# Two residual graph layers: factored attention, then gated kernel mixing over channels

A Trainium2 kernel in raw Bass, and a series of changes to it. Each change is traced through the code, then its result is given.

Five engine programs run over B batches, and each pass finishes the second layer of batch `b` while the first layer of batch `c = after(b, 1)` and the normalisation of batch `a = after(b, 2)` are started between its steps. The tensor engine does the products into eight PSUM banks, in most cases with each operand split into a high and a low part; the scalar engine makes the high copies and the exponentials, and the vector engine makes the low parts, statistics and row scales. Pool computes powers, pair sums and the first residual, and the sync engine loads `xt` and stores `x1`, both with two buffers chosen by batch parity. All order between engines comes from counting semaphores, mostly one per produced value, whose wait counts in the loop are linear in the batch number `b.n` or in `b.half`. The loop runs two batches per trip, and on the four compute engines the last two batches are issued after it with the work on batches past the end switched off.

## The inputs

The reference program's inputs, by name, type and shape:

~~~text
x: float32 [32, 256, 512]
adj: float32 [256, 256]
L0_gnn_wq: float32 [256]
L0_gnn_wk: float32 [256]
L0_gnn_bm: float32 [256]
L1_gnn_W_lang: float32 [512, 512]
L1_gnn_W_grav: float32 [512, 512]
L1_gnn_W_V: float32 [512, 512]
L1_gnn_W_O: float32 [512, 512]
L1_gnn_gate_logit: float32 []
L1_gnn_log_sigma: float32 []
~~~

## The kernel

This version passes the check below.

~~~python
from collections import namedtuple
from contextlib import ExitStack
import concourse.bass as bass
from concourse import mybir
Batch = namedtuple("Batch", "n p half")
def after(b, k):
    return Batch(b.n + k, (b.p + k) % 2, b.half + (b.p + k) // 2)
def graph_layers_kernel(nc, x, adj, adj_wq_wk, bm, wl_t, wg_t, wv, wo_t, gate_logit, log_sigma, out):
    f32 = mybir.dt.float32
    f32r = mybir.dt.float32r
    ALU = mybir.AluOpType
    ACT = mybir.ActivationFunctionType
    AX_X = mybir.AxisListType.X
    B, C, N = x.shape
    P = 128
    RT = C // P
    FT = N // P
    CQ = C + 2
    LN_EPS = 1e-5
    DEG_EPS = 1e-8
    NORM_EPS = 1e-8
    SLOPE = 0.01
    SHIFT = 44.0
    T_MAX = 2 * SHIFT / (1 - SLOPE)
    x_v = x.rearrange("b (r p) n -> b p r n", p=P)
    out_v = out.rearrange("b (r p) n -> b p r n", p=P)
    ctx = ExitStack()
    with ctx:
        def sb(name, shape, dt=f32):
            return ctx.enter_context(nc.sbuf_tensor(name, shape, dt))
        def sem(name):
            return ctx.enter_context(nc.semaphore(name))
        ident = sb("ident", [P, P])
        ones_col = sb("ones_col", [P, 1])
        minus_half = sb("minus_half", [P, RT])
        neg_shift = sb("neg_shift", [P, 1])
        adj_off = sb("adj_off", [P, RT, C])
        bm_col = sb("bm_col", [P, RT])
        wcat = sb("wcat", [P, RT, CQ])
        wcat_hi = sb("wcat_hi", [P, RT, CQ], f32r)
        wcat_lo = sb("wcat_lo", [P, RT, CQ], f32r)
        stage_a = sb("stage_a", [P, FT, N])
        stage_b = sb("stage_b", [P, FT, N])
        wl_hi = sb("wl_hi", [P, FT, N], f32r)
        wl_lo = sb("wl_lo", [P, FT, N], f32r)
        wg_hi = sb("wg_hi", [P, FT, N], f32r)
        wg_lo = sb("wg_lo", [P, FT, N], f32r)
        m_hi = sb("m_hi", [P, FT, N], f32r)
        m_lo = sb("m_lo", [P, FT, N], f32r)
        gate_in = sb("gate_in", [P, 2])
        gate_exp = sb("gate_exp", [P, 2])
        gate_den = sb("gate_den", [P, 2])
        gate_inv = sb("gate_inv", [P, 2])
        xt = [sb(f"xt{p}", [P, RT, N]) for p in range(2)]
        x1 = [sb(f"x1_{p}", [P, RT, N]) for p in range(2)]
        stats = sb("stats", [P, 2, RT, 6])
        mean_var = sb("mean_var", [P, 2, RT, 2])
        var_eps = sb("var_eps", [P, 2, RT])
        rstd = sb("rstd", [P, 2, RT])
        shift = sb("shift", [P, 2, RT])
        h = sb("h", [P, RT, N])
        h_hi = sb("h_hi", [P, RT, N], f32r)
        h_lo = sb("h_lo", [P, RT, N], f32r)
        gt_hi = sb("gt_hi", [P, FT, C], f32r)
        gt_lo = sb("gt_lo", [P, FT, C], f32r)
        qk = sb("qk", [P, FT, 2])
        q_top = sb("q_top", [P, 1])
        q_max = sb("q_max", [P, 1])
        cols = sb("cols", [P, 2, FT])
        a_col = sb("a_col", [P, FT])
        b_col = sb("b_col", [P, FT])
        r_col = sb("r_col", [P, FT])
        r_row = sb("r_row", [P, N])
        pw = sb("pw", [P, FT, N])
        pw_hi = sb("pw_hi", [P, FT, N], f32r)
        pw_lo = sb("pw_lo", [P, FT, N], f32r)
        pair_sum = sb("pair_sum", [P, 2, N])
        pw_sum = sb("pw_sum", [P, N])
        rinv_col = sb("rinv_col", [P, FT])
        rinv_row = sb("rinv_row", [P, N])
        yn = sb("yn", [P, RT, N])
        h2 = sb("h2", [P, RT, N])
        h2t_hi = sb("h2t_hi", [P, FT, C], f32r)
        h2t_lo = sb("h2t_lo", [P, FT, C], f32r)
        zl_hi = sb("zl_hi", [P, FT, C], f32r)
        zl_lo = sb("zl_lo", [P, FT, C], f32r)
        zg_hi = sb("zg_hi", [P, FT, C], f32r)
        zg_lo = sb("zg_lo", [P, FT, C], f32r)
        v_hi = sb("v_hi", [P, RT, N], f32r)
        v_lo = sb("v_lo", [P, RT, N], f32r)
        diag = sb("diag", [P, 4, P])
        sq = sb("sq", [P, 2, RT])
        sq_guard = sb("sq_guard", [P, RT])
        rnorm = sb("rnorm", [P, RT])
        norm_row = sb("norm_row", [P, 2, C])
        al = sb("al", [P, RT, C])
        dist = sb("dist", [P, RT, C])
        ag = sb("ag", [P, RT, C])
        kl = sb("kl", [P, RT, C])
        kg = sb("kg", [P, RT, C])
        kmat = sb("kmat", [P, RT, C])
        row_sum = sb("row_sum", [P, 2, RT])
        deg_scale = sb("deg_scale", [P, 2, RT])
        gate_coef = sb("gate_coef", [P, 2, RT])
        deg = sb("deg", [P, 2, RT])
        deg_guard = sb("deg_guard", [P, 2, RT])
        deg_inv = sb("deg_inv", [P, 2, RT])
        row_coef = sb("row_coef", [P, 2, RT])
        kt_hi = sb("kt_hi", [P, RT, C], f32r)
        kt_lo = sb("kt_lo", [P, RT, C], f32r)
        bank = [ctx.enter_context(nc.psum_tensor(f"bank{i}", [P, 512], f32)) for i in range(8)]
        GT_BANK = [4, 2, 3, 4]
        M_BANK = [0, 1, 5, 6]
        SUM_BANK, ROW_BANK, GL_BANK, GG_BANK, KT_BANK = 4, 7, 5, 6, 4
        names = """weights_in adj_in small_in wlg_in wvo_in x_in0 x_in1 stored0 stored1
            ident_zero ident_done consts_done adj_off_done wcat_split gate_exp_done gate_den_done
            gate_inv_done gate_coef_done wlg_hi wlg_lo m_done m_hi_done m_lo_done
            stats1 aggr1 var1 rstd1 shift1 h_done h_hi_done h_lo_done
            gt_done gt_hi_done qk_done gt_lo_done q_top_done q_row_done q_max_done cols_done
            exps_done r_row_done r_copied pw_done pw_hi_done pw_lo_done pair_done sum_done
            y_done sums_done rinv_done rinv_row_done rinv_copied yn_done relu_done x1_done
            stats2 aggr2 var2 rstd2 shift2 h2_done h2t_done h2t_hi_done h2t_lo_done
            zl_done zl_hi_done zl_lo_done zg_done zg_hi_done zg_lo_done
            gl_done gg_done sq_done guard_done rnorm_done norm_row_done norm_copied
            al_done dist_done dist2_done ag_done kl_done kg_done scale_done deg_done
            deg_guard_done deg_inv_done row_coef_done kg_scaled_done k_done
            kt_done kt_hi_done kt_lo_done v_done v_hi_done v_lo_done out_done added""".split()
        s = namedtuple("Semaphores", names)(*[sem(n) for n in names])
        x_in = [s.x_in0, s.x_in1]
        stored = [s.stored0, s.stored1]
        block = ctx.enter_context(nc.Block())
        def f(t):
            return t.bitcast(f32)
        @block.sync
        def _(sp):
            def load_x(b):
                sp.dma_start(xt[b.p][:, :, :], x_v[b.n]).then_inc(x_in[b.p], 16)
            def load_next_x(b):
                sp.wait_ge(s.x1_done, RT * (b.n + 1))
                load_x(after(b, 2))
            def store(b):
                sp.wait_ge(s.added, RT * (b.n + 1))
                sp.dma_start(out_v[b.n], x1[b.p][:, :, :]).then_inc(stored[b.p], 16)
            load_x(Batch(0, 0, 0))
            sp.dma_start(wcat[:, :, :], adj_wq_wk.rearrange("(r p) o -> p r o", p=P)).then_inc(s.weights_in, 16)
            sp.dma_start(bm_col[:, :], bm.rearrange("(r p) -> p r", p=P),
                         allow_slow_non_contiguous=True).then_inc(s.small_in, 16)
            load_x(Batch(1, 1, 0))
            sp.dma_start(gate_in[:, 0:1], gate_logit.partition_broadcast(P)).then_inc(s.small_in, 16)
            sp.dma_start(gate_in[:, 1:2], log_sigma.partition_broadcast(P)).then_inc(s.small_in, 16)
            sp.dma_start(stage_a[:, :, :], wl_t.rearrange("(t p) e -> p t e", p=P)).then_inc(s.wlg_in, 16)
            sp.dma_start(stage_b[:, :, :], wg_t.rearrange("(t p) e -> p t e", p=P)).then_inc(s.wlg_in, 16)
            sp.dma_start(adj_off[:, :, :], adj.rearrange("(r p) m -> p r m", p=P)).then_inc(s.adj_in, 16)
            sp.wait_ge(s.wlg_lo, 2)
            sp.dma_start(stage_a[:, :, :], wv.rearrange("(t p) d -> p t d", p=P)).then_inc(s.wvo_in, 16)
            sp.dma_start(stage_b[:, :, :], wo_t.rearrange("(t p) e -> p t e", p=P)).then_inc(s.wvo_in, 16)
            load_next_x(Batch(0, 0, 0))
            with sp.Fori(0, (B - 4) // 2) as i:
                for k in (1, 2):
                    b = Batch(2 * i + k, k % 2, i + k // 2)
                    load_next_x(b)
                    store(after(b, -1))
            for n in range(B - 3, B):
                if n + 2 < B:
                    load_next_x(Batch(n, n % 2, n // 2))
                store(Batch(n - 1, (n - 1) % 2, (n - 1) // 2))
            store(Batch(B - 1, (B - 1) % 2, (B - 1) // 2))
            for p in range(2):
                sp.wait_ge(stored[p], 1 + 16 * (B // 2))
        def run_batches(eng, iteration):
            with eng.Fori(0, (B - 2) // 2) as i:
                for p in range(2):
                    iteration(Batch(2 * i + p, p, i), True, True)
            iteration(Batch(B - 2, 0, B // 2 - 1), True, False)
            iteration(Batch(B - 1, 1, B // 2 - 1), False, False)
        FIRST = Batch(0, 0, 0)
        @block.tensor
        def _(pe):
            def product(dst, pairs):
                last = None
                for n, (lh, ll, rh, rl) in enumerate(pairs):
                    nc.tensor.matmul(dst, lh, rh, start=(n == 0), stop=False)
                    nc.tensor.matmul(dst, lh, rl, start=False, stop=False)
                    last = nc.tensor.matmul(dst, ll, rh, start=False, stop=(n == len(pairs) - 1))
                return last
            def row_of(dst, col):
                return nc.tensor.matmul(dst, col.broadcast_to((P, P)), ident[:, :], is_transpose=True,
                                        start=True, stop=True)
            def adj_h(c):
                pe.wait_ge(s.h_hi_done, c.n + 1)
                pe.wait_ge(s.h_lo_done, c.n + 1)
                for j in range(FT):
                    if j == FT - 1:
                        pe.wait_ge(s.gt_lo_done, FT * c.n + 1)
                    js = slice(j * P, (j + 1) * P)
                    product(bank[GT_BANK[j]][:, 0:CQ],
                            [(h_hi[:, r, js], h_lo[:, r, js], wcat_hi[:, r, :], wcat_lo[:, r, :])
                             for r in range(RT)]).then_inc(s.gt_done, 1)
            def max_q(c):
                pe.wait_ge(s.q_top_done, c.n + 1)
                row_of(bank[ROW_BANK][:, 0:P], q_top[:, 0:1]).then_inc(s.q_row_done, 1)
            def rows_r(c):
                pe.wait_ge(s.exps_done, 3 * (c.n + 1))
                for j in range(FT):
                    last = row_of(bank[ROW_BANK][:, j * P:(j + 1) * P], r_col[:, j:j + 1])
                last.then_inc(s.r_row_done, 1)
            def weighted(c, r):
                for j in range(FT):
                    if r == 0:
                        pe.wait_ge(s.pw_hi_done, FT * c.n + j + 1)
                        pe.wait_ge(s.pw_lo_done, FT * c.n + j + 1)
                        if j == 0:
                            pe.wait_ge(s.gt_lo_done, FT * (c.n + 1))
                    rs = slice(r * P, (r + 1) * P)
                    dst = bank[2 + r][:, :]
                    nc.tensor.matmul(dst, gt_hi[:, j, rs], pw_hi[:, j, :], start=(j == 0), stop=False)
                    nc.tensor.matmul(dst, gt_hi[:, j, rs], pw_lo[:, j, :], start=False, stop=False)
                    last = nc.tensor.matmul(dst, gt_lo[:, j, rs], pw_hi[:, j, :], start=False, stop=(j == FT - 1))
                last.then_inc(s.y_done, 1)
            def column_sums(c):
                pe.wait_ge(s.sum_done, c.n + 1)
                for j in range(FT):
                    last = nc.tensor.matmul(bank[SUM_BANK][:, j:j + 1], pw_sum[:, j * P:(j + 1) * P],
                                            ones_col[:, :], start=True, stop=True)
                last.then_inc(s.sums_done, 1)
            def rows_rinv(c, norms_before):
                pe.wait_ge(s.rinv_done, c.n + 1)
                pe.wait_ge(s.r_copied, c.n + 1)
                if norms_before:
                    pe.wait_ge(s.norm_copied, c.n)
                for j in range(FT):
                    last = row_of(bank[ROW_BANK][:, j * P:(j + 1) * P], rinv_col[:, j:j + 1])
                last.then_inc(s.rinv_row_done, 1)
            def transpose_h2(c):
                pe.wait_ge(s.h2_done, RT * (c.n + 1))
                for half in range(2):
                    for t in range(2):
                        for r in range(RT):
                            d = 2 * half + t
                            last = nc.tensor.transpose(bank[2 + half][:, t * C + r * P:t * C + (r + 1) * P],
                                                       h2[:, r, d * P:(d + 1) * P], ident[:, :])
                    last.then_inc(s.h2t_done, 1)
            def project(b, w_hi, w_lo, done, tiles):
                for e in tiles:
                    es = slice(e * P, (e + 1) * P)
                    last = product(bank[e // 2][:, (e % 2) * C:(e % 2 + 1) * C],
                                   [(w_hi[:, d, es], w_lo[:, d, es], h2t_hi[:, d, :], h2t_lo[:, d, :])
                                    for d in range(FT)])
                last.then_inc(done, 1)
            def gram(b, z_hi, z_lo, where, done):
                for r in range(RT):
                    rs = slice(r * P, (r + 1) * P)
                    last = product(bank[where][:, r * C:(r + 1) * C],
                                   [(z_hi[:, e, rs], z_lo[:, e, rs], z_hi[:, e, :], z_lo[:, e, :])
                                    for e in range(FT)])
                last.then_inc(done, 1)
            def rows_norms(b):
                pe.wait_ge(s.rnorm_done, b.n + 1)
                pe.wait_ge(s.sq_done, 4 * (b.n + 1))
                for r in range(RT):
                    row_of(bank[ROW_BANK][:, r * P:(r + 1) * P], rnorm[:, r:r + 1])
                for r in range(RT):
                    last = row_of(bank[ROW_BANK][:, C + r * P:C + (r + 1) * P], sq[:, 1, r:r + 1])
                last.then_inc(s.norm_row_done, 1)
            def values(b, r):
                rs = slice(r * P, (r + 1) * P)
                product(bank[r][:, :], [(h2t_hi[:, d, rs], h2t_lo[:, d, rs], m_hi[:, d, :], m_lo[:, d, :])
                                        for d in range(FT)]).then_inc(s.v_done, 1)
            def transpose_k(b):
                pe.wait_ge(s.k_done, RT * (b.n + 1))
                for m in range(RT):
                    for r in range(RT):
                        last = nc.tensor.transpose(bank[KT_BANK][:, m * C + r * P:m * C + (r + 1) * P],
                                                   kmat[:, r, m * P:(m + 1) * P], ident[:, :])
                last.then_inc(s.kt_done, 1)
            def mix(b):
                pe.wait_ge(s.kt_lo_done, b.n + 1)
                pe.wait_ge(s.v_lo_done, RT * (b.n + 1))
                for r in range(RT):
                    rs = slice(r * P, (r + 1) * P)
                    product(bank[GL_BANK + r][:, :],
                            [(kt_hi[:, m, rs], kt_lo[:, m, rs], v_hi[:, m, :], v_lo[:, m, :])
                             for m in range(RT)]).then_inc(s.out_done, 1)
            pe.wait_ge(s.ident_done, 1)
            pe.wait_ge(s.consts_done, 2)
            pe.wait_ge(s.wcat_split, 2)
            adj_h(FIRST)
            max_q(FIRST)
            rows_r(FIRST)
            pe.wait_ge(s.wvo_in, 32)
            for d in range(FT):
                for k in range(FT):
                    last = nc.tensor.matmul(bank[M_BANK[d]][:, :], stage_a[:, k, d * P:(d + 1) * P],
                                            stage_b[:, k, :], start=(k == 0), stop=(k == FT - 1))
                last.then_inc(s.m_done, 1)
            weighted(FIRST, 0)
            column_sums(FIRST)
            weighted(FIRST, 1)
            rows_rinv(FIRST, False)
            pe.wait_ge(s.m_lo_done, FT)
            transpose_h2(FIRST)
            def iteration(b, layer0, _):
                c = after(b, 1)
                pe.wait_ge(s.h2t_hi_done, 2 * (b.n + 1))
                pe.wait_ge(s.h2t_lo_done, 2 * (b.n + 1))
                project(b, wl_hi, wl_lo, s.zl_done, (0, 1))
                project(b, wl_hi, wl_lo, s.zl_done, (2, 3))
                if layer0:
                    adj_h(c)
                pe.wait_ge(s.zl_lo_done, 2 * b.n + 1)
                project(b, wg_hi, wg_lo, s.zg_done, (0, 1))
                if layer0:
                    max_q(c)
                pe.wait_ge(s.zl_lo_done, 2 * b.n + 2)
                project(b, wg_hi, wg_lo, s.zg_done, (2, 3))
                if layer0:
                    rows_r(c)
                gram(b, zl_hi, zl_lo, GL_BANK, s.gl_done)
                pe.wait_ge(s.zg_lo_done, 2 * (b.n + 1))
                gram(b, zg_hi, zg_lo, GG_BANK, s.gg_done)
                if layer0:
                    weighted(c, 0)
                    column_sums(c)
                rows_norms(b)
                if layer0:
                    weighted(c, 1)
                    rows_rinv(c, True)
                values(b, 0)
                transpose_k(b)
                values(b, 1)
                if layer0:
                    transpose_h2(c)
                mix(b)
            run_batches(pe, iteration)
        @block.scalar
        def _(act):
            def normalised(b, src, done, which, ready):
                act.wait_ge(ready, b.n + 1)
                for r in range(RT):
                    nc.scalar.activation(done[0][:, r, :], src[:, r, :], ACT.Relu,
                                         bias=shift[:, which, r:r + 1],
                                         scale=rstd[:, which, r:r + 1]).then_inc(done[1], 1)
            def high_h(a):
                act.wait_ge(s.h_done, RT * (a.n + 1))
                nc.scalar.copy(h_hi[:, :, :], h[:, :, :]).then_inc(s.h_hi_done, 1)
            def high_gt(c):
                for j in range(FT):
                    act.wait_ge(s.gt_done, FT * c.n + j + 1)
                    nc.scalar.copy(gt_hi[:, j, :], bank[GT_BANK[j]][:, 0:C]).then_inc(s.gt_hi_done, 1)
            def exps(c):
                act.wait_ge(s.cols_done, 2 * (c.n + 1))
                nc.scalar.activation(r_col[:, :], cols[:, 1, :], ACT.Exp, bias=neg_shift[:, 0:1],
                                     scale=1 - SLOPE).then_inc(s.exps_done, 1)
                nc.scalar.activation(a_col[:, :], cols[:, 0, :], ACT.Exp).then_inc(s.exps_done, 1)
                nc.scalar.activation(b_col[:, :], cols[:, 0, :], ACT.Exp, bias=neg_shift[:, 0:1],
                                     scale=SLOPE).then_inc(s.exps_done, 1)
            def copy_r(c):
                act.wait_ge(s.r_row_done, c.n + 1)
                nc.scalar.copy(r_row[:, :], bank[ROW_BANK][:, :]).then_inc(s.r_copied, 1)
            def high_pw(c):
                for j in range(FT):
                    act.wait_ge(s.pw_done, FT * c.n + j + 1)
                    nc.scalar.copy(pw_hi[:, j, :], pw[:, j, :]).then_inc(s.pw_hi_done, 1)
            def copy_rinv(c):
                act.wait_ge(s.rinv_row_done, c.n + 1)
                nc.scalar.copy(rinv_row[:, :], bank[ROW_BANK][:, :]).then_inc(s.rinv_copied, 1)
            def relu_y(c):
                for r in range(RT):
                    act.wait_ge(s.yn_done, RT * c.n + r + 1)
                    nc.scalar.activation(yn[:, r, :], yn[:, r, :], ACT.Relu,
                                         bias=bm_col[:, r:r + 1]).then_inc(s.relu_done, 1)
            def high(wait_on, count, dst, src, done):
                act.wait_ge(wait_on, count)
                nc.scalar.copy(dst, src).then_inc(done, 1)
            def two_tiles(t, i):
                return t[:, 2 * i:2 * i + 2, :].rearrange("p t c -> p (t c)")
            def high_h2t(c):
                for i in range(2):
                    high(s.h2t_done, 2 * c.n + i + 1, two_tiles(h2t_hi, i), bank[2 + i][:, :], s.h2t_hi_done)
            act.wait_ge(s.consts_done, 2)
            act.wait_ge(s.weights_in, 16)
            nc.scalar.copy(wcat_hi[:, :, :], wcat[:, :, :]).then_inc(s.wcat_split, 1)
            normalised(FIRST, xt[0], (h, s.h_done), 0, s.shift1)
            high_h(FIRST)
            act.wait_ge(s.small_in, 48)
            nc.scalar.activation(gate_exp[:, 0:1], gate_in[:, 0:1], ACT.Exp, scale=-1.0).then_inc(s.gate_exp_done, 1)
            nc.scalar.activation(gate_exp[:, 1:2], gate_in[:, 1:2], ACT.Exp).then_inc(s.gate_exp_done, 1)
            high_gt(FIRST)
            exps(FIRST)
            copy_r(FIRST)
            act.wait_ge(s.wlg_in, 32)
            nc.scalar.copy(wl_hi[:, :, :], stage_a[:, :, :]).then_inc(s.wlg_hi, 1)
            nc.scalar.copy(wg_hi[:, :, :], stage_b[:, :, :]).then_inc(s.wlg_hi, 1)
            high_pw(FIRST)
            act.wait_ge(s.h_lo_done, 1)
            act.wait_ge(s.gt_done, FT)
            normalised(after(FIRST, 1), xt[1], (h, s.h_done), 0, s.shift1)
            high_h(after(FIRST, 1))
            for d in range(FT):
                high(s.m_done, d + 1, m_hi[:, d, :], bank[M_BANK[d]][:, :], s.m_hi_done)
            copy_rinv(FIRST)
            relu_y(FIRST)
            normalised(FIRST, x1[0], (h2, s.h2_done), 1, s.shift2)
            high_h2t(FIRST)
            def iteration(b, layer0, norm0):
                c, a = after(b, 1), after(b, 2)
                high(s.zl_done, 2 * b.n + 1, two_tiles(zl_hi, 0), bank[0][:, :], s.zl_hi_done)
                high(s.zl_done, 2 * b.n + 2, two_tiles(zl_hi, 1), bank[1][:, :], s.zl_hi_done)
                if layer0:
                    high_gt(c)
                if norm0:
                    normalised(a, xt[a.p], (h, s.h_done), 0, s.shift1)
                    high_h(a)
                high(s.zg_done, 2 * b.n + 1, two_tiles(zg_hi, 0), bank[0][:, :], s.zg_hi_done)
                if layer0:
                    exps(c)
                high(s.zg_done, 2 * b.n + 2, two_tiles(zg_hi, 1), bank[1][:, :], s.zg_hi_done)
                if layer0:
                    copy_r(c)
                    high_pw(c)
                high(s.norm_row_done, b.n + 1, norm_row[:, :, :].rearrange("p s c -> p (s c)"),
                     bank[ROW_BANK][:, :], s.norm_copied)
                if layer0:
                    copy_rinv(c)
                act.wait_ge(s.dist2_done, RT * (b.n + 1))
                nc.scalar.activation(ag[:, :, :], dist[:, :, :], ACT.Exp,
                                     scale=gate_inv[:, 1:2]).then_inc(s.ag_done, 1)
                if layer0:
                    relu_y(c)
                high(s.v_done, RT * b.n + 1, v_hi[:, 0, :], bank[0][:, :], s.v_hi_done)
                if layer0:
                    normalised(c, x1[c.p], (h2, s.h2_done), 1, s.shift2)
                high(s.kt_done, b.n + 1, kt_hi[:, :, :].rearrange("p r c -> p (r c)"), bank[KT_BANK][:, :],
                     s.kt_hi_done)
                high(s.v_done, RT * b.n + 2, v_hi[:, 1, :], bank[1][:, :], s.v_hi_done)
                if layer0:
                    high_h2t(c)
            run_batches(act, iteration)
        @block.gpsimd
        def _(pool):
            def power(dst, src, ready, count, done):
                pool.wait_ge(ready, count)
                nc.gpsimd.tensor_tensor(dst, src, minus_half[:, :], ALU.pow).then_inc(done, 1)
            def sum_pw(c):
                pool.wait_ge(s.pw_done, FT * (c.n + 1))
                nc.gpsimd.tensor_tensor(pair_sum[:, :, :], pw[:, 0:2, :], pw[:, 2:4, :], ALU.add).then_inc(s.pair_done, 1)
                pool.wait_ge(s.pair_done, c.n + 1)
                nc.gpsimd.tensor_tensor(pw_sum[:, :], pair_sum[:, 0, :], pair_sum[:, 1, :], ALU.add).then_inc(s.sum_done, 1)
            def residual(c, stored_before):
                if stored_before is not None:
                    pool.wait_ge(stored[c.p], stored_before)
                for r in range(RT):
                    pool.wait_ge(s.relu_done, RT * c.n + r + 1)
                    nc.gpsimd.tensor_tensor(x1[c.p][:, r, :], xt[c.p][:, r, :], yn[:, r, :], ALU.add).then_inc(s.x1_done, 1)
            nc.gpsimd.memset(minus_half[:, :], -0.5).then_inc(s.consts_done, 1)
            nc.gpsimd.memset(ident[:, :], 0.0).then_inc(s.ident_zero, 1)
            pool.wait_ge(s.ident_zero, 1)
            nc.gpsimd.affine_select(out=ident[:, :], in_=ident[:, :], compare_op=ALU.not_equal, fill=1.0, base=0,
                                    pattern=[[-1, P]], channel_multiplier=1).then_inc(s.ident_done, 1)
            pool.wait_ge(s.consts_done, 2)
            power(rstd[:, 0, :], var_eps[:, 0, :], s.var1, 1, s.rstd1)
            pool.wait_ge(s.adj_in, 16)
            nc.gpsimd.affine_select(out=adj_off[:, :, :], in_=adj_off[:, :, :], compare_op=ALU.not_equal, fill=0.0,
                                    base=0, pattern=[[P, RT], [-1, C]], channel_multiplier=1).then_inc(s.adj_off_done, 1)
            power(rstd[:, 0, :], var_eps[:, 0, :], s.var1, 2, s.rstd1)
            sum_pw(FIRST)
            residual(FIRST, None)
            power(rstd[:, 1, :], var_eps[:, 1, :], s.var2, 1, s.rstd2)
            def iteration(b, layer0, norm0):
                c, a = after(b, 1), after(b, 2)
                if norm0:
                    power(rstd[:, 0, :], var_eps[:, 0, :], s.var1, a.n + 1, s.rstd1)
                if layer0:
                    sum_pw(c)
                power(rnorm[:, :], sq_guard[:, :], s.guard_done, b.n + 1, s.rnorm_done)
                if layer0:
                    residual(c, 1 + 16 * c.half)
                    power(rstd[:, 1, :], var_eps[:, 1, :], s.var2, c.n + 1, s.rstd2)
            run_batches(pool, iteration)
        @block.vector
        def _(dve):
            def low(wait_on, count, dst, src, hi, done):
                dve.wait_ge(wait_on, count)
                nc.vector.tensor_tensor(dst, src, f(hi), ALU.subtract).then_inc(done, 1)
            def statistics(b, src, which, src_ready, counts, stat_sem):
                for r in range(RT):
                    dve.wait_ge(src_ready, counts[r])
                    nc.vector.bn_stats(stats[:, which, r, :], src[:, r, :]).then_inc(stat_sem, 1)
                dve.wait_ge(stat_sem, RT * (b.n + 1))
            def aggregate(b, which, aggr_sem, var_sem):
                for r in range(RT):
                    nc.vector.bn_aggr(mean_var[:, which, r, :], stats[:, which, r, :]).then_inc(aggr_sem, 1)
                dve.wait_ge(aggr_sem, RT * (b.n + 1))
                nc.vector.tensor_scalar(var_eps[:, which, :], mean_var[:, which, :, 1], LN_EPS, None,
                                        ALU.add).then_inc(var_sem, 1)
            def statistics1(a):
                statistics(a, xt[a.p], 0, x_in[a.p], [16 * (a.half + 1)] * RT, s.stats1)
            def aggregate1(a):
                aggregate(a, 0, s.aggr1, s.var1)
            def statistics2(c):
                statistics(c, x1[c.p], 1, s.x1_done, [RT * c.n + r + 1 for r in range(RT)], s.stats2)
            def aggregate2(c):
                aggregate(c, 1, s.aggr2, s.var2)
            def minus_mean_rstd(b, which, rstd_sem, shift_sem):
                dve.wait_ge(rstd_sem, b.n + 1)
                nc.vector.scalar_tensor_tensor(out=shift[:, which, :], in0=mean_var[:, which, :, 0], scalar=-1.0,
                                               in1=rstd[:, which, :], op0=ALU.mult, op1=ALU.mult).then_inc(shift_sem, 1)
            def low_gt(c):
                for j in range(FT):
                    dve.wait_ge(s.gt_hi_done, FT * c.n + j + 1)
                    nc.vector.tensor_copy(qk[:, j, :], bank[GT_BANK[j]][:, C:CQ]).then_inc(s.qk_done, 1)
                    nc.vector.tensor_tensor(gt_lo[:, j, :], bank[GT_BANK[j]][:, 0:C], f(gt_hi[:, j, :]),
                                            ALU.subtract).then_inc(s.gt_lo_done, 1)
                dve.wait_ge(s.qk_done, FT * (c.n + 1))
                nc.vector.reduce_max(q_top[:, :], qk[:, :, 0], AX_X).then_inc(s.q_top_done, 1)
            def columns(c):
                dve.wait_ge(s.q_row_done, c.n + 1)
                nc.vector.reduce_max(q_max[:, :], bank[ROW_BANK][:, 0:P], AX_X).then_inc(s.q_max_done, 1)
                dve.wait_ge(s.q_max_done, c.n + 1)
                nc.vector.tensor_scalar(cols[:, 1, :], qk[:, :, 1], q_max[:, 0:1], T_MAX, ALU.add,
                                        ALU.min).then_inc(s.cols_done, 1)
                nc.vector.tensor_scalar(cols[:, 0, :], qk[:, :, 0], q_max[:, 0:1], None,
                                        ALU.subtract).then_inc(s.cols_done, 1)
            def weights_p(c):
                dve.wait_ge(s.r_copied, c.n + 1)
                dve.wait_ge(s.exps_done, 3 * (c.n + 1))
                for j in range(FT):
                    nc.vector.tensor_scalar(pw[:, j, :], r_row[:, :], a_col[:, j:j + 1], b_col[:, j:j + 1],
                                            ALU.mult, ALU.max).then_inc(s.pw_done, 1)
            def low_p(c):
                for j in range(FT):
                    low(s.pw_hi_done, FT * c.n + j + 1, pw_lo[:, j, :], pw[:, j, :], pw_hi[:, j, :], s.pw_lo_done)
            def invert_sums(c):
                dve.wait_ge(s.sums_done, c.n + 1)
                nc.vector.reciprocal(rinv_col[:, :], bank[SUM_BANK][:, 0:FT]).then_inc(s.rinv_done, 1)
            def normalise_y(c):
                dve.wait_ge(s.rinv_copied, c.n + 1)
                for r in range(RT):
                    dve.wait_ge(s.y_done, RT * c.n + r + 1)
                    nc.vector.tensor_tensor(yn[:, r, :], bank[2 + r][:, :], rinv_row[:, :], ALU.mult).then_inc(s.yn_done, 1)
            def two_tiles(t, i):
                return t[:, 2 * i:2 * i + 2, :].rearrange("p t c -> p (t c)")
            def low_h2t(c):
                for i in range(2):
                    low(s.h2t_hi_done, 2 * c.n + i + 1, two_tiles(h2t_lo, i), bank[2 + i][:, :],
                        two_tiles(h2t_hi, i), s.h2t_lo_done)
            def squared_norms(b):
                for g, (where, ready) in enumerate(((GL_BANK, s.gl_done), (GG_BANK, s.gg_done))):
                    dve.wait_ge(ready, b.n + 1)
                    for r in range(RT):
                        at = r * C + r * P
                        nc.vector.tensor_tensor_reduce(
                            out=diag[:, 2 * g + r, :], in0=bank[where][:, at:at + P], in1=ident[:, :], scale=1.0,
                            scalar=0.0, op0=ALU.mult, op1=ALU.add, accum_out=sq[:, g, r:r + 1]).then_inc(s.sq_done, 1)
                    if g == 0:
                        dve.wait_ge(s.sq_done, 4 * b.n + RT)
                        nc.vector.tensor_scalar(sq_guard[:, :], sq[:, 0, :], NORM_EPS * NORM_EPS, None,
                                                ALU.max).then_inc(s.guard_done, 1)
            def kernels(b):
                dve.wait_ge(s.norm_copied, b.n + 1)
                dve.wait_ge(s.sq_done, 4 * (b.n + 1))
                gg = bank[GG_BANK][:, :].rearrange("p (r c) -> p r c", r=RT)
                gl = bank[GL_BANK][:, :].rearrange("p (r c) -> p r c", r=RT)
                nc.vector.scalar_tensor_tensor(
                    out=dist[:, :, :], in0=gg, scalar=-2.0, in1=norm_row[:, 1:2, :].broadcast_to((P, RT, C)),
                    op0=ALU.mult, op1=ALU.add).then_inc(s.dist_done, 1)
                nc.vector.scalar_tensor_tensor(
                    out=al[:, :, :], in0=gl, scalar=0.0, in1=norm_row[:, 0:1, :].broadcast_to((P, RT, C)),
                    op0=ALU.max, op1=ALU.mult).then_inc(s.al_done, 1)
                dve.wait_ge(s.dist_done, b.n + 1)
                for r in range(RT):
                    nc.vector.tensor_scalar(dist[:, r, :], dist[:, r, :], sq[:, 1, r:r + 1], 0.0, ALU.add,
                                            ALU.max).then_inc(s.dist2_done, 1)
            def masked(b, src, ready, count, dst, g, done):
                dve.wait_ge(ready, count)
                for r in range(RT):
                    nc.vector.tensor_tensor_reduce(
                        out=dst[:, r, :], in0=src[:, r, :], in1=adj_off[:, r, :], scale=1.0, scalar=0.0,
                        op0=ALU.mult, op1=ALU.add, accum_out=row_sum[:, g, r:r + 1]).then_inc(done, 1)
            def row_scales(b):
                nc.vector.tensor_copy(deg_scale[:, 0, :], rnorm[:, :]).then_inc(s.scale_done, 1)
                nc.vector.tensor_scalar(gate_coef[:, 0, :], rnorm[:, :], gate_inv[:, 0:1], None,
                                        ALU.mult).then_inc(s.scale_done, 1)
            def combine(b):
                dve.wait_ge(s.kl_done, RT * (b.n + 1))
                dve.wait_ge(s.kg_done, RT * (b.n + 1))
                dve.wait_ge(s.scale_done, 2 * (b.n + 1))
                nc.vector.tensor_tensor(deg[:, :, :], row_sum[:, :, :], deg_scale[:, :, :], ALU.mult).then_inc(s.deg_done, 1)
                dve.wait_ge(s.deg_done, b.n + 1)
                nc.vector.tensor_scalar(deg_guard[:, :, :], deg[:, :, :], DEG_EPS, None, ALU.max).then_inc(s.deg_guard_done, 1)
                dve.wait_ge(s.deg_guard_done, b.n + 1)
                nc.vector.reciprocal(deg_inv[:, :, :], deg_guard[:, :, :]).then_inc(s.deg_inv_done, 1)
                dve.wait_ge(s.deg_inv_done, b.n + 1)
                nc.vector.tensor_tensor(row_coef[:, :, :], deg_inv[:, :, :], gate_coef[:, :, :], ALU.mult).then_inc(s.row_coef_done, 1)
                dve.wait_ge(s.row_coef_done, b.n + 1)
                for r in range(RT):
                    nc.vector.tensor_scalar(dist[:, r, :], kg[:, r, :], row_coef[:, 1, r:r + 1], None,
                                            ALU.mult).then_inc(s.kg_scaled_done, 1)
                for r in range(RT):
                    dve.wait_ge(s.kg_scaled_done, RT * b.n + r + 1)
                    nc.vector.scalar_tensor_tensor(
                        out=kmat[:, r, :], in0=kl[:, r, :], scalar=row_coef[:, 0, r:r + 1], in1=dist[:, r, :],
                        op0=ALU.mult, op1=ALU.add).then_inc(s.k_done, 1)
            def low_v(b, r):
                low(s.v_hi_done, RT * b.n + r + 1, v_lo[:, r, :], bank[r][:, :], v_hi[:, r, :], s.v_lo_done)
            def low_kt(b):
                low(s.kt_hi_done, b.n + 1, kt_lo[:, :, :].rearrange("p r c -> p (r c)"), bank[KT_BANK][:, :],
                    kt_hi[:, :, :].rearrange("p r c -> p (r c)"), s.kt_lo_done)
            def add_result(b):
                for r in range(RT):
                    dve.wait_ge(s.out_done, RT * b.n + r + 1)
                    nc.vector.tensor_tensor(x1[b.p][:, r, :], bank[GL_BANK + r][:, :], x1[b.p][:, r, :],
                                            ALU.add).then_inc(s.added, 1)
            nc.vector.memset(neg_shift[:, :], -SHIFT).then_inc(stored[0], 1)
            nc.vector.memset(deg_scale[:, 1, :], 1.0).then_inc(stored[1], 1)
            nc.vector.memset(ones_col[:, :], 1.0).then_inc(s.consts_done, 1)
            dve.wait_ge(s.consts_done, 2)
            statistics1(FIRST)
            aggregate1(FIRST)
            low(s.wcat_split, 1, wcat_lo[:, :, :], wcat[:, :, :], wcat_hi[:, :, :], s.wcat_split)
            minus_mean_rstd(FIRST, 0, s.rstd1, s.shift1)
            low(s.h_hi_done, 1, h_lo[:, :, :], h[:, :, :], h_hi[:, :, :], s.h_lo_done)
            dve.wait_ge(s.gate_exp_done, 2)
            nc.vector.tensor_scalar(gate_den[:, 0:1], gate_exp[:, 0:1], 1.0, None, ALU.add).then_inc(s.gate_den_done, 1)
            nc.vector.tensor_scalar(gate_den[:, 1:2], gate_exp[:, 1:2], gate_exp[:, 1:2], -2.0, ALU.mult,
                                    ALU.mult).then_inc(s.gate_den_done, 1)
            dve.wait_ge(s.gate_den_done, 2)
            nc.vector.reciprocal(gate_inv[:, :], gate_den[:, :]).then_inc(s.gate_inv_done, 1)
            dve.wait_ge(s.gate_inv_done, 1)
            for r in range(RT):
                nc.vector.tensor_scalar(gate_coef[:, 1, r:r + 1], gate_inv[:, 0:1], -1.0, 1.0, ALU.mult,
                                        ALU.add).then_inc(s.gate_coef_done, 1)
            low_gt(FIRST)
            columns(FIRST)
            low(s.wlg_hi, 1, wl_lo[:, :, :], stage_a[:, :, :], wl_hi[:, :, :], s.wlg_lo)
            low(s.wlg_hi, 2, wg_lo[:, :, :], stage_b[:, :, :], wg_hi[:, :, :], s.wlg_lo)
            weights_p(FIRST)
            low_p(FIRST)
            statistics1(after(FIRST, 1))
            aggregate1(after(FIRST, 1))
            minus_mean_rstd(after(FIRST, 1), 0, s.rstd1, s.shift1)
            low(s.h_hi_done, 2, h_lo[:, :, :], h[:, :, :], h_hi[:, :, :], s.h_lo_done)
            for d in range(FT):
                low(s.m_hi_done, d + 1, m_lo[:, d, :], bank[M_BANK[d]][:, :], m_hi[:, d, :], s.m_lo_done)
            invert_sums(FIRST)
            normalise_y(FIRST)
            statistics2(FIRST)
            aggregate2(FIRST)
            minus_mean_rstd(FIRST, 1, s.rstd2, s.shift2)
            low_h2t(FIRST)
            dve.wait_ge(s.adj_off_done, 1)
            dve.wait_ge(s.gate_coef_done, 2)
            def iteration(b, layer0, norm0):
                c, a = after(b, 1), after(b, 2)
                if norm0:
                    statistics1(a)
                low(s.zl_hi_done, 2 * b.n + 1, two_tiles(zl_lo, 0), bank[0][:, :], two_tiles(zl_hi, 0), s.zl_lo_done)
                if norm0:
                    aggregate1(a)
                    minus_mean_rstd(a, 0, s.rstd1, s.shift1)
                low(s.zl_hi_done, 2 * b.n + 2, two_tiles(zl_lo, 1), bank[1][:, :], two_tiles(zl_hi, 1), s.zl_lo_done)
                if layer0:
                    low_gt(c)
                if norm0:
                    low(s.h_hi_done, a.n + 1, h_lo[:, :, :], h[:, :, :], h_hi[:, :, :], s.h_lo_done)
                low(s.zg_hi_done, 2 * b.n + 1, two_tiles(zg_lo, 0), bank[0][:, :], two_tiles(zg_hi, 0), s.zg_lo_done)
                if layer0:
                    columns(c)
                low(s.zg_hi_done, 2 * b.n + 2, two_tiles(zg_lo, 1), bank[1][:, :], two_tiles(zg_hi, 1), s.zg_lo_done)
                if layer0:
                    weights_p(c)
                    low_p(c)
                squared_norms(b)
                if layer0:
                    invert_sums(c)
                kernels(b)
                if layer0:
                    normalise_y(c)
                masked(b, al, s.al_done, b.n + 1, kl, 0, s.kl_done)
                masked(b, ag, s.ag_done, b.n + 1, kg, 1, s.kg_done)
                if layer0:
                    statistics2(c)
                row_scales(b)
                if layer0:
                    aggregate2(c)
                combine(b)
                if layer0:
                    minus_mean_rstd(c, 1, s.rstd2, s.shift2)
                low_v(b, 0)
                low_kt(b)
                low_v(b, 1)
                if layer0:
                    low_h2t(c)
                add_result(b)
            run_batches(dve, iteration)
def kernel(**inputs):
    import numpy as np
    import concourse.bacc as bacc
    from concourse import mybir as mb
    from concourse.bass_utils import run_bass_kernel_spmd
    given = {name: np.asarray(a) for name, a in inputs.items()}
    laid = {
        "x": given["x"],
        "adj": given["adj"],
        "adj_wq_wk": np.concatenate([given["adj"].T, given["L0_gnn_wq"][:, None], given["L0_gnn_wk"][:, None]], axis=1),
        "bm": given["L0_gnn_bm"],
        "wl_t": given["L1_gnn_W_lang"].T,
        "wg_t": given["L1_gnn_W_grav"].T,
        "wv": given["L1_gnn_W_V"],
        "wo_t": given["L1_gnn_W_O"].T,
        "gate_logit": given["L1_gnn_gate_logit"].reshape(1),
        "log_sigma": given["L1_gnn_log_sigma"].reshape(1),
    }
    nc = bacc.Bacc("TRN2", target_bir_lowering=False, num_devices=1)
    arrays, args = {}, []
    for name, a in laid.items():
        arrays[f"in_{name}"] = np.ascontiguousarray(a)
        args.append(nc.dram_tensor(f"in_{name}", a.shape, mb.dt.from_np(a.dtype), kind="ExternalInput").ap())
    args.append(nc.dram_tensor("out_x", given["x"].shape, mb.dt.float32, kind="ExternalOutput").ap())
    graph_layers_kernel(nc, *args)
    r = run_bass_kernel_spmd(nc, [arrays], core_ids=[0])
    return r.results[0]["out_x"]
~~~

## The check

Each version is built for the chip and then run in the instruction-level simulator with its race detector on. The run must end, and the outputs must be finite and agree with the reference within bounds. A version can fail by a data race (a PSUM bank conflict among them), a semaphore race, a deadlock, NaN or inf, wrong values, a read of memory that it has not written, or a refusal by the build. The simulator fills memory that was never written with NaN and refuses most reads of bytes that still belong to an earlier tile.

## Change 1, to the kernel above

~~~diff
--- before.py
+++ after.py
@@ -114,7 +114,7 @@
         SUM_BANK, ROW_BANK, GL_BANK, GG_BANK, KT_BANK = 4, 7, 5, 6, 4
         names = """weights_in adj_in small_in wlg_in wvo_in x_in0 x_in1 stored0 stored1
             ident_zero ident_done consts_done adj_off_done wcat_split gate_exp_done gate_den_done
-            gate_inv_done gate_coef_done wlg_hi wlg_lo m_done m_hi_done m_lo_done
+            gate_inv_done gate_coef_done wlg_hi wlg_lo m_done m_hi_done m_lo_done stage_free
             stats1 aggr1 var1 rstd1 shift1 h_done h_hi_done h_lo_done
             gt_done gt_hi_done qk_done gt_lo_done q_top_done q_row_done q_max_done cols_done
             exps_done r_row_done r_copied pw_done pw_hi_done pw_lo_done pair_done sum_done
@@ -166,7 +166,7 @@
                 store(Batch(n - 1, (n - 1) % 2, (n - 1) // 2))
             store(Batch(B - 1, (B - 1) % 2, (B - 1) // 2))
             for p in range(2):
-                sp.wait_ge(stored[p], 1 + 16 * (B // 2))
+                sp.wait_ge(stored[p], 16 * (B // 2))
         def run_batches(eng, iteration):
             with eng.Fori(0, (B - 2) // 2) as i:
                 for p in range(2):
~~~

The change declares a semaphore `stage_free` that nothing uses and lowers the sync engine's final wait on `stored[p]` from `1 + 16 * (B // 2)` to `16 * (B // 2)`. Two things are to be checked: whether `residual`'s `1 + 16 * c.half` matches everything that increments `stored`, and whether the final count on `stored[p]` is reachable only once every engine's share of the last store has landed.

Two kinds of increment reach `stored[p]`. The memset of `neg_shift` adds 1 to `stored[0]`, that of `deg_scale` adds 1 to `stored[1]`, and every `store` of that parity adds 16. When Pool runs `residual(c, 1 + 16 * c.half)`, exactly `c.half` earlier batches share the parity, and the store of `c` itself waits for `added`, which needs this residual. The available total is `1 + 16 * c.half`, so this wait needs every unit and holds.

At the end each parity has `B // 2` stores, so its total is `1 + 16 * (B // 2)`. The sync engine now waits for one less. The Trainium skill's DMA page says that the 16 arrives as separate +1 writes from engines that finish independently; a 128-partition store uses all 16. The memset and all stores but the last give `16 * (B // 2) - 15`, and fifteen engines of the last store bring that to `16 * (B // 2)`. The wait can pass while the sixteenth engine's share of `out_v` is still on its way.

Verdict: it fails with a semaphore race.

Result: the version failed with a semaphore race.

~~~text
SemaphoreRace: SP (I-124) waits for semaphore $107 stored0 >= 256, which can be met part-way through SP (I-120) (incremented it to 257): on hardware the wait may pass before all of it has landed.
~~~

## Change 2, to the kernel above

~~~diff
--- before.py
+++ after.py
@@ -256,7 +256,6 @@
                 last.then_inc(done, 1)
             def rows_norms(b):
                 pe.wait_ge(s.rnorm_done, b.n + 1)
-                pe.wait_ge(s.sq_done, 4 * (b.n + 1))
                 for r in range(RT):
                     row_of(bank[ROW_BANK][:, r * P:(r + 1) * P], rnorm[:, r:r + 1])
                 for r in range(RT):
~~~

The change removes the tensor engine's wait on `sq_done` from `rows_norms`, which leaves `rnorm_done` as that function's only wait. Two things are to be checked: whether both columns of `sq[:, 1, :]` are written for this batch before `rows_norms` reads them, and whether `copy_r` has finished reading `bank[ROW_BANK]` before `rows_norms` overwrites it.

In `squared_norms(b)` the vector engine writes `sq[:, 0, :]`, then `sq_guard`, which raises `guard_done`. Only then does it wait for `gg_done` and write `sq[:, 1, 0]` and `sq[:, 1, 1]`. Pool's `power` waits for `guard_done` and raises `rnorm_done`, so `rnorm_done` covers vector work up to `sq_guard` and no further. The tensor engine's other waits reach less far: `pw_lo_done` and `sum_done` stand for `low_p(c)` and `weights_p(c)`, issued before `squared_norms(b)`. It raises `gg_done` itself, which says nothing of the reductions that follow. The `row_of` on `sq[:, 1, r:r + 1]` is therefore unordered against the write of `sq[:, 1, 0]`.

For `bank[ROW_BANK]`, `weights_p(c)` waits for `r_copied` before raising `pw_done`, the scalar engine's `high_pw` follows that, and `weighted(c, 0)` waits for `pw_hi_done` ahead of `rows_norms(b)`. That place holds. The read of `sq` remains a race, and it can take the previous batch's squared norms.

Verdict: it fails with a data race.

Result: the version failed with a data race.

~~~text
RaceCondition: Single-core race (core 0)
READ(sq) without proper synchronization with prior op WRITE(sq) which is DVE instruction #97, but this READ is only synchronized with DVE instructions through #96.
Prior Instruction I-1983 : DVE TENSOR_TENSOR_REDUCE wait:S[gg_done]>=R[DVE_tmp_1916] out=[dt.float32@diag_set+256:[[512, 128], [1, 128]], dt.float32@sq_set+2:[[4, 128], [1, 1]]] in=[dt.float32@bank6_set:[[512, 128], [1, 128]], dt.float32@ident_set:[[128, 128], [1, 128]], 0, 1] isa_opcode=174 verify=True op_name=TENSOR_TENSOR_REDUCE rd1_en=True subdim=0 shape=CustomDveShape.TTSS imm2=0.0 row=1 perf_max=0 stateful=False 
[cut]
~~~

## Change 3, to the kernel above

~~~diff
--- before.py
+++ after.py
@@ -114,7 +114,7 @@
         SUM_BANK, ROW_BANK, GL_BANK, GG_BANK, KT_BANK = 4, 7, 5, 6, 4
         names = """weights_in adj_in small_in wlg_in wvo_in x_in0 x_in1 stored0 stored1
             ident_zero ident_done consts_done adj_off_done wcat_split gate_exp_done gate_den_done
-            gate_inv_done gate_coef_done wlg_hi wlg_lo m_done m_hi_done m_lo_done
+            gate_inv_done gate_coef_done wlg_hi wlg_lo m_done m_hi_done m_lo_done stage_free
             stats1 aggr1 var1 rstd1 shift1 h_done h_hi_done h_lo_done
             gt_done gt_hi_done qk_done gt_lo_done q_top_done q_row_done q_max_done cols_done
             exps_done r_row_done r_copied pw_done pw_hi_done pw_lo_done pair_done sum_done
@@ -166,7 +166,7 @@
                 store(Batch(n - 1, (n - 1) % 2, (n - 1) // 2))
             store(Batch(B - 1, (B - 1) % 2, (B - 1) // 2))
             for p in range(2):
-                sp.wait_ge(stored[p], 1 + 16 * (B // 2))
+                sp.wait_ge(stored[p], 16 * (B // 2))
         def run_batches(eng, iteration):
             with eng.Fori(0, (B - 2) // 2) as i:
                 for p in range(2):
@@ -438,7 +438,7 @@
             run_batches(act, iteration)
         @block.gpsimd
         def _(pool):
-            def power(dst, src, ready, count, done):
+            def power(dst, src, which, ready, count, done):
                 pool.wait_ge(ready, count)
                 nc.gpsimd.tensor_tensor(dst, src, minus_half[:, :], ALU.pow).then_inc(done, 1)
             def sum_pw(c):
@@ -458,24 +458,24 @@
             nc.gpsimd.affine_select(out=ident[:, :], in_=ident[:, :], compare_op=ALU.not_equal, fill=1.0, base=0,
                                     pattern=[[-1, P]], channel_multiplier=1).then_inc(s.ident_done, 1)
             pool.wait_ge(s.consts_done, 2)
-            power(rstd[:, 0, :], var_eps[:, 0, :], s.var1, 1, s.rstd1)
+            power(rstd[:, 0, :], var_eps[:, 0, :], 0, s.var1, 1, s.rstd1)
             pool.wait_ge(s.adj_in, 16)
             nc.gpsimd.affine_select(out=adj_off[:, :, :], in_=adj_off[:, :, :], compare_op=ALU.not_equal, fill=0.0,
                                     base=0, pattern=[[P, RT], [-1, C]], channel_multiplier=1).then_inc(s.adj_off_done, 1)
-            power(rstd[:, 0, :], var_eps[:, 0, :], s.var1, 2, s.rstd1)
+            power(rstd[:, 0, :], var_eps[:, 0, :], 0, s.var1, 2, s.rstd1)
             sum_pw(FIRST)
             residual(FIRST, None)
-            power(rstd[:, 1, :], var_eps[:, 1, :], s.var2, 1, s.rstd2)
+            power(rstd[:, 1, :], var_eps[:, 1, :], 0, s.var2, 1, s.rstd2)
             def iteration(b, layer0, norm0):
                 c, a = after(b, 1), after(b, 2)
                 if norm0:
-                    power(rstd[:, 0, :], var_eps[:, 0, :], s.var1, a.n + 1, s.rstd1)
+                    power(rstd[:, 0, :], var_eps[:, 0, :], 0, s.var1, a.n + 1, s.rstd1)
                 if layer0:
                     sum_pw(c)
-                power(rnorm[:, :], sq_guard[:, :], s.guard_done, b.n + 1, s.rnorm_done)
-                if layer0:
-                    residual(c, 1 + 16 * c.half)
-                    power(rstd[:, 1, :], var_eps[:, 1, :], s.var2, c.n + 1, s.rstd2)
+                power(rnorm[:, :], sq_guard[:, :], 0, s.guard_done, b.n + 1, s.rnorm_done)
+                if layer0:
+                    residual(c, 16 * c.half)
+                    power(rstd[:, 1, :], var_eps[:, 1, :], 0, s.var2, c.n + 1, s.rstd2)
             run_batches(pool, iteration)
         @block.vector
         def _(dve):
@@ -611,8 +611,8 @@
                     dve.wait_ge(s.out_done, RT * b.n + r + 1)
                     nc.vector.tensor_tensor(x1[b.p][:, r, :], bank[GL_BANK + r][:, :], x1[b.p][:, r, :],
                                             ALU.add).then_inc(s.added, 1)
-            nc.vector.memset(neg_shift[:, :], -SHIFT).then_inc(stored[0], 1)
-            nc.vector.memset(deg_scale[:, 1, :], 1.0).then_inc(stored[1], 1)
+            nc.vector.memset(neg_shift[:, :], -SHIFT)
+            nc.vector.memset(deg_scale[:, 1, :], 1.0)
             nc.vector.memset(ones_col[:, :], 1.0).then_inc(s.consts_done, 1)
             dve.wait_ge(s.consts_done, 2)
             statistics1(FIRST)
~~~

The change drops the `stored` increments from the `neg_shift` and `deg_scale` memsets, removes the 1 from both waits on `stored`, and adds an unused `stage_free` semaphore and `which` argument. Two things are to be checked: whether `consts_done` orders both memsets before the reads in `exps` and `combine`, and whether `16 * c.half` in `residual` means the earlier store from `x1[c.p]` has finished.

The vector engine issues the memsets of `neg_shift`, `deg_scale` and `ones_col` in that order, and the third raises `consts_done`. Pool's `minus_half` gives the other unit, so a count of 2 needs both. The scalar engine waits for 2 before anything else, and `exps` reads `neg_shift` later. The vector engine waits for 2 as well, long before `combine` reads `deg_scale`. The Trainium skill's PSUM page makes VectorE's queue strict FIFO, so the increment on the `ones_col` memset covers the memsets of `neg_shift` and `deg_scale` ahead of it. Both memsets are ordered, as in the kernel above, where neither reader waits on `stored` either.

`stored[p]` now counts stores alone, 16 each. Before `residual(c, 16 * c.half)` the parity has `c.half` earlier stores, and the store of `c` needs `added`, which needs this residual. The value `16 * c.half` is thus the whole available total, reached only when each of those stores has landed in full. For `c.n` = 1 it is 0, and `x1[1]` has no earlier store. The final `16 * (B // 2)` is likewise the full total.

Verdict: it passes the check.

Result: the version passed the check.

## Change 4, on top of change 3

~~~diff
--- before.py
+++ after.py
@@ -315,6 +315,7 @@
                 project(b, wg_hi, wg_lo, s.zg_done, (2, 3))
                 if layer0:
                     rows_r(c)
+                pe.wait_ge(s.added, RT * b.n)
                 gram(b, zl_hi, zl_lo, GL_BANK, s.gl_done)
                 pe.wait_ge(s.zg_lo_done, 2 * (b.n + 1))
                 gram(b, zg_hi, zg_lo, GG_BANK, s.gg_done)
@@ -611,8 +612,8 @@
                     dve.wait_ge(s.out_done, RT * b.n + r + 1)
                     nc.vector.tensor_tensor(x1[b.p][:, r, :], bank[GL_BANK + r][:, :], x1[b.p][:, r, :],
                                             ALU.add).then_inc(s.added, 1)
-            nc.vector.memset(neg_shift[:, :], -SHIFT)
-            nc.vector.memset(deg_scale[:, 1, :], 1.0)
+            nc.vector.memset(neg_shift[:, :], -SHIFT).then_inc(stored[0], 1)
+            nc.vector.memset(deg_scale[:, 1, :], 1.0).then_inc(stored[1], 1)
             nc.vector.memset(ones_col[:, :], 1.0).then_inc(s.consts_done, 1)
             dve.wait_ge(s.consts_done, 2)
             statistics1(FIRST)
~~~

The change makes the tensor engine wait for `added` before the first `gram` and puts the `stored` increments back on the `neg_shift` and `deg_scale` memsets. Two things are to be checked: whether `added` can reach `RT * b.n` without later tensor work, and whether `16 * c.half` and `16 * (B // 2)` on `stored` are reached only after the stores they stand for have fully landed.

`add_result(b)` raises `added` twice a batch, and it closes the vector engine's iteration. For batch `b.n - 1` it needs `out_done` from `mix`, and before that `low_h2t`, fed by `transpose_h2`. Both tensor calls end the tensor engine's previous iteration, ahead of the new wait. So `RT * b.n` is reachable without later tensor work, and for the first batch it is 0.

`stored[0]` gets 1 from the `neg_shift` memset again, while `residual` waits for `16 * c.half` as in the version it starts from. Batch 1 has `c.half` = 0. Batch 2 has parity 0 and `c.half` = 1, so Pool waits for 16 on the store of batch 0. By the Trainium skill's DMA page each of that store's 16 engines adds its own 1. The memset's 1 plus fifteen engines make 16, and Pool may overwrite `x1[0]` while the sixteenth engine's share is outstanding.

The sync engine's final `16 * (B // 2)` is short by the same 1, but Pool meets its wait at batch 2, long before the last store.

Verdict: it fails with a semaphore race.

Result: the version failed with a semaphore race.

~~~text
SemaphoreRace: Pool (I-2413) waits for semaphore $107 stored0 >= 16, which can be met part-way through SP (I-94) (incremented it to 17): on hardware the wait may pass before all of it has landed.
~~~

## Change 5, on top of change 3

~~~diff
--- before.py
+++ after.py
@@ -315,6 +315,7 @@
                 project(b, wg_hi, wg_lo, s.zg_done, (2, 3))
                 if layer0:
                     rows_r(c)
+                pe.wait_ge(s.added, RT * b.n)
                 gram(b, zl_hi, zl_lo, GL_BANK, s.gl_done)
                 pe.wait_ge(s.zg_lo_done, 2 * (b.n + 1))
                 gram(b, zg_hi, zg_lo, GG_BANK, s.gg_done)
~~~

The change adds a tensor engine wait for `added` to reach `RT * b.n` before the first `gram` of each iteration. Two things are to be checked: whether the vector engine can finish the previous batch's `add_result` without anything the tensor engine issues after this wait, and whether that count covers the reads of both `bank[GL_BANK]` and `bank[GG_BANK]` before either `gram` overwrites them.

`added` is raised only by `add_result`, the last call of each vector iteration. For batch `b.n - 1` it waits for `out_done`, raised by `mix`, the last call of the tensor engine's previous iteration. The vector steps just before it, `low_v`, `low_kt` and `low_h2t`, are fed through the scalar engine by `values`, `transpose_k` and `transpose_h2`, all issued ahead of that `mix`. Nothing after the new wait is needed, so no circle closes. The tensor engine has also just waited for `zl_lo_done` at `2 * b.n + 2`, which the vector engine issues behind that `add_result`. For the first batch the count is 0.

`add_result` reads `bank[GL_BANK + r]` for `r` = 0 and 1, which are banks 5 and 6, that is `GL_BANK` and `GG_BANK`, and each read raises `added` by 1. With `RT` = 2, `RT * b.n` needs both reads of every earlier batch. Before the first batch the readers of banks 5 and 6 are the `m_hi` and `m_lo` splits, which `pe.wait_ge(s.m_lo_done, FT)` covers. Both `gram` calls therefore write banks whose readers have finished.

Verdict: it passes the check.

Result: the version passed the check.

## Change 6, on top of change 5

~~~diff
--- before.py
+++ after.py
@@ -256,7 +256,6 @@
                 last.then_inc(done, 1)
             def rows_norms(b):
                 pe.wait_ge(s.rnorm_done, b.n + 1)
-                pe.wait_ge(s.sq_done, 4 * (b.n + 1))
                 for r in range(RT):
                     row_of(bank[ROW_BANK][:, r * P:(r + 1) * P], rnorm[:, r:r + 1])
                 for r in range(RT):
@@ -483,25 +482,22 @@
             def low(wait_on, count, dst, src, hi, done):
                 dve.wait_ge(wait_on, count)
                 nc.vector.tensor_tensor(dst, src, f(hi), ALU.subtract).then_inc(done, 1)
-            def statistics(b, src, which, src_ready, counts, stat_sem):
+            def statistics(b, src, which, src_ready, counts, sems):
+                stat_sem, aggr_sem, var_sem = sems
                 for r in range(RT):
                     dve.wait_ge(src_ready, counts[r])
                     nc.vector.bn_stats(stats[:, which, r, :], src[:, r, :]).then_inc(stat_sem, 1)
-                dve.wait_ge(stat_sem, RT * (b.n + 1))
-            def aggregate(b, which, aggr_sem, var_sem):
-                for r in range(RT):
+                for r in range(RT):
+                    dve.wait_ge(stat_sem, RT * b.n + r + 1)
                     nc.vector.bn_aggr(mean_var[:, which, r, :], stats[:, which, r, :]).then_inc(aggr_sem, 1)
                 dve.wait_ge(aggr_sem, RT * (b.n + 1))
                 nc.vector.tensor_scalar(var_eps[:, which, :], mean_var[:, which, :, 1], LN_EPS, None,
                                         ALU.add).then_inc(var_sem, 1)
             def statistics1(a):
-                statistics(a, xt[a.p], 0, x_in[a.p], [16 * (a.half + 1)] * RT, s.stats1)
-            def aggregate1(a):
-                aggregate(a, 0, s.aggr1, s.var1)
+                statistics(a, xt[a.p], 0, x_in[a.p], [16 * (a.half + 1)] * RT, (s.stats1, s.aggr1, s.var1))
             def statistics2(c):
-                statistics(c, x1[c.p], 1, s.x1_done, [RT * c.n + r + 1 for r in range(RT)], s.stats2)
-            def aggregate2(c):
-                aggregate(c, 1, s.aggr2, s.var2)
+                statistics(c, x1[c.p], 1, s.x1_done, [RT * c.n + r + 1 for r in range(RT)],
+                           (s.stats2, s.aggr2, s.var2))
             def minus_mean_rstd(b, which, rstd_sem, shift_sem):
                 dve.wait_ge(rstd_sem, b.n + 1)
                 nc.vector.scalar_tensor_tensor(out=shift[:, which, :], in0=mean_var[:, which, :, 0], scalar=-1.0,
@@ -617,7 +613,6 @@
             nc.vector.memset(ones_col[:, :], 1.0).then_inc(s.consts_done, 1)
             dve.wait_ge(s.consts_done, 2)
             statistics1(FIRST)
-            aggregate1(FIRST)
             low(s.wcat_split, 1, wcat_lo[:, :, :], wcat[:, :, :], wcat_hi[:, :, :], s.wcat_split)
             minus_mean_rstd(FIRST, 0, s.rstd1, s.shift1)
             low(s.h_hi_done, 1, h_lo[:, :, :], h[:, :, :], h_hi[:, :, :], s.h_lo_done)
@@ -638,7 +633,6 @@
             weights_p(FIRST)
             low_p(FIRST)
             statistics1(after(FIRST, 1))
-            aggregate1(after(FIRST, 1))
             minus_mean_rstd(after(FIRST, 1), 0, s.rstd1, s.shift1)
             low(s.h_hi_done, 2, h_lo[:, :, :], h[:, :, :], h_hi[:, :, :], s.h_lo_done)
             for d in range(FT):
@@ -646,7 +640,6 @@
             invert_sums(FIRST)
             normalise_y(FIRST)
             statistics2(FIRST)
-            aggregate2(FIRST)
             minus_mean_rstd(FIRST, 1, s.rstd2, s.shift2)
             low_h2t(FIRST)
             dve.wait_ge(s.adj_off_done, 1)
@@ -657,7 +650,6 @@
                     statistics1(a)
                 low(s.zl_hi_done, 2 * b.n + 1, two_tiles(zl_lo, 0), bank[0][:, :], two_tiles(zl_hi, 0), s.zl_lo_done)
                 if norm0:
-                    aggregate1(a)
                     minus_mean_rstd(a, 0, s.rstd1, s.shift1)
                 low(s.zl_hi_done, 2 * b.n + 2, two_tiles(zl_lo, 1), bank[1][:, :], two_tiles(zl_hi, 1), s.zl_lo_done)
                 if layer0:
@@ -678,12 +670,10 @@
                 if layer0:
                     normalise_y(c)
                 masked(b, al, s.al_done, b.n + 1, kl, 0, s.kl_done)
+                row_scales(b)
                 masked(b, ag, s.ag_done, b.n + 1, kg, 1, s.kg_done)
                 if layer0:
                     statistics2(c)
-                row_scales(b)
-                if layer0:
-                    aggregate2(c)
                 combine(b)
                 if layer0:
                     minus_mean_rstd(c, 1, s.rstd2, s.shift2)
~~~

The change removes the `sq_done` wait from `rows_norms`, folds `aggregate` into `statistics` with one wait per row tile, and moves `row_scales` ahead of the second `masked`. Two things are to be checked: whether `sq[:, 1, :]` is complete for this batch when `rows_norms` reads it, and whether each `bn_aggr` waits for the `bn_stats` that wrote its slice of `stats`.

The vector engine writes `sq[:, 1, r]` in the second pass of `squared_norms(b)`, after `sq_guard` has raised `guard_done` and after its wait for `gg_done`. `rows_norms(b)` keeps only `rnorm_done`, which Pool raises once `guard_done` reaches `b.n + 1`. That orders the tensor engine behind `sq_guard`, with two reductions still to come. Its wait on `added` at `RT * b.n` reaches the previous batch's `add_result`, and `pw_lo_done` reaches `low_p(c)`; both lie before `squared_norms(b)`. So the `row_of` on `sq[:, 1, r:r + 1]` can run before the reduction that fills `sq[:, 1, 0]`.

In `statistics`, each batch raises `stat_sem` `RT` = 2 times in row order, and the `bn_aggr` of row `r` waits for `RT * b.n + r + 1`, which includes the `bn_stats` of its own slice. The moved `row_scales` still follows `kernels(b)`, whose `norm_copied` wait lies behind `rnorm_done`, and `combine` still waits for `scale_done`. These hold. The tensor engine's read of `sq` is a data race and can broadcast the previous batch's norms into `norm_row`.

Verdict: it fails with a data race.

Result: the version failed with a data race.

~~~text
RaceCondition: Single-core race (core 0)
READ(sq) without proper synchronization with prior op WRITE(sq) which is DVE instruction #97, but this READ is only synchronized with DVE instructions through #96.
Prior Instruction I-1993 : DVE TENSOR_TENSOR_REDUCE wait:S[gg_done]>=R[DVE_tmp_1928] out=[dt.float32@diag_set+256:[[512, 128], [1, 128]], dt.float32@sq_set+2:[[4, 128], [1, 1]]] in=[dt.float32@bank6_set:[[512, 128], [1, 128]], dt.float32@ident_set:[[128, 128], [1, 128]], 0, 1] isa_opcode=174 verify=True op_name=TENSOR_TENSOR_REDUCE rd1_en=True subdim=0 shape=CustomDveShape.TTSS imm2=0.0 row=1 perf_max=0 stateful=False 
[cut]
~~~
